# Start-up and tail rework of the split-fp32 MoE kernel: finer first loads, gate coefficients broadcast through a K=1 matmul, a two-bank final output, and engine programs emitted without a Block

A Trainium2 kernel in raw Bass, reviewed for correctness before it was run.

## The reference

~~~python
import numpy as np
import jax
import jax.numpy as jnp
def _softmax(x, axis=-1):
    return jax.nn.softmax(x, axis=axis)
def _gelu(x):
    return jax.nn.gelu(x, approximate=True)
def _silu(x):
    return jax.nn.silu(x)
def _sigmoid(x):
    return jax.nn.sigmoid(x)
def _layernorm(x, axis=-1, eps=1e-05):
    m = jnp.mean(x, axis=axis, keepdims=True)
    v = jnp.var(x, axis=axis, keepdims=True)
    return (x - m) / jnp.sqrt(v + eps)
def _scatter_add(tgt, idx, src, axis=0):
    return tgt.at[idx].add(src)
def _segment_sum(src, seg, n):
    return jax.ops.segment_sum(src, seg, n)
kernel_name = 'mk_cond_resid_d1_seqx_r8_4de8da'
def setup_inputs(seed: int=0):
    np.random.seed(seed)
    _w = jnp.asarray
    def _rec_inputs():
        import jax
        import jax.numpy as jnp
        _rk = jax.random.key(seed)
        x = -0.0005207 + 1.001 * jax.random.normal(jax.random.fold_in(_rk, 1), (8, 128, 128), jnp.float32)
        _lenS = 128 - jax.random.randint(jax.random.fold_in(_rk, 7), (8,), 0, max(1, 128 // 4) + 1, jnp.int32)
        _lenS2 = 128 - jax.random.randint(jax.random.fold_in(_rk, 8), (8,), 0, max(1, 128 // 4) + 1, jnp.int32)
        fside_Bx8_0 = jax.random.uniform(jax.random.fold_in(_rk, 11), (8, 8), jnp.float32, 0.0, 0.556406)
        condB_sharedgateprob = jax.random.uniform(jax.random.fold_in(_rk, 12), (8,), jnp.float32, 0.0, 0.794948)
        return (x, fside_Bx8_0, condB_sharedgateprob)
    x, fside_Bx8_0, condB_sharedgateprob = _rec_inputs()
    def _L0_cond_setup():
        import jax, jax.numpy as jnp
        import numpy as np
        E, B, S, D, F = (8, 2, 128, 128, 512)
        key = jax.random.key(seed)
        ks = jax.random.split(key, 9)
        sc_d = 1.0 / np.sqrt(D)
        sc_f = 1.0 / np.sqrt(F)
        hidden_states = jax.random.normal(ks[0], (B, S, D), dtype=jnp.float32)
        gating_probs = jax.nn.softmax(jax.random.normal(ks[1], (B, E), dtype=jnp.float32), axis=-1)
        shared_gate_prob = jax.nn.sigmoid(jax.random.normal(ks[2], (B, 1), dtype=jnp.float32))
        Wg = jax.random.normal(ks[3], (E, D, F), dtype=jnp.float32) * sc_d
        Wu = jax.random.normal(ks[4], (E, D, F), dtype=jnp.float32) * sc_d
        Wd = jax.random.normal(ks[5], (E, F, D), dtype=jnp.float32) * sc_f
        Sg = jax.random.normal(ks[6], (D, F), dtype=jnp.float32) * sc_d
        Su = jax.random.normal(ks[7], (D, F), dtype=jnp.float32) * sc_d
        Sd = jax.random.normal(ks[8], (F, D), dtype=jnp.float32) * sc_f
        return {'hidden_states': hidden_states, 'gating_probs': gating_probs, 'shared_gate_prob': shared_gate_prob, 'Wg': Wg, 'Wu': Wu, 'Wd': Wd, 'Sg': Sg, 'Su': Su, 'Sd': Sd}
    _L0_cond_all = _L0_cond_setup()
    _L0_cond_in = {k: v for k, v in _L0_cond_all.items() if k in ('Wg', 'Wu', 'Wd', 'Sg', 'Su', 'Sd')}
    del _L0_cond_all
    return {'x': x, 'fside_Bx8_0': fside_Bx8_0, 'condB_sharedgateprob': condB_sharedgateprob, 'L0_cond_Wg': _L0_cond_in['Wg'], 'L0_cond_Wu': _L0_cond_in['Wu'], 'L0_cond_Wd': _L0_cond_in['Wd'], 'L0_cond_Sg': _L0_cond_in['Sg'], 'L0_cond_Su': _L0_cond_in['Su'], 'L0_cond_Sd': _L0_cond_in['Sd']}
def reference(x, fside_Bx8_0, condB_sharedgateprob, L0_cond_Wg, L0_cond_Wu, L0_cond_Wd, L0_cond_Sg, L0_cond_Su, L0_cond_Sd):
    import jax
    import jax.numpy as jnp
    def _L0_cond_ref(hidden_states, gating_probs, shared_gate_prob, Wg, Wu, Wd, Sg, Su, Sd):
        import jax, jax.numpy as jnp
        import numpy as np
        E, B, S, D, F = (8, 2, 128, 128, 512)
        h = hidden_states
        g = jnp.einsum('bsd,edf->ebsf', h, Wg)
        u = jnp.einsum('bsd,edf->ebsf', h, Wu)
        expert_outs = jnp.einsum('ebsf,efd->ebsd', jax.nn.silu(g) * u, Wd)
        expert_output = jnp.einsum('be,ebsd->bsd', gating_probs, expert_outs)
        shared = jnp.einsum('bsf,fd->bsd', jax.nn.silu(h @ Sg) * (h @ Su), Sd)
        sg = shared_gate_prob[:, :, None]
        return (1.0 - sg) * expert_output + sg * shared
    x = x + _L0_cond_ref(x, fside_Bx8_0, condB_sharedgateprob[:, None], L0_cond_Wg, L0_cond_Wu, L0_cond_Wd, L0_cond_Sg, L0_cond_Su, L0_cond_Sd)
    return x
_drawn_inputs = setup_inputs
def setup_inputs(seed=0):
    import zlib
    import numpy as np
    out = dict(_drawn_inputs(seed))
    spreads = {}
    factors = {}
    for name, (base, spread) in spreads.items():
        noise = np.random.default_rng([zlib.crc32(name.encode()), seed]).standard_normal(out[name].shape)
        drawn = base * np.exp(spread * noise) if base else spread * noise
        out[name] = jnp.asarray(drawn.astype(out[name].dtype))
    for name, factor in factors.items():
        out[name] = (out[name] * factor).astype(out[name].dtype)
    return out
~~~

## The kernel before

This version passed the check below.

~~~python
from contextlib import ExitStack
import concourse.bass as bass
from concourse import mybir
FP32 = mybir.dt.float32
FP32R = mybir.dt.float32r
BF16 = mybir.dt.bfloat16
ALU = mybir.AluOpType
ACT = mybir.ActivationFunctionType
P = 128
HALVES = 2
LAG = 2
BANKS = 2
HB = 4
BLK = 32
NAT = [(0, 0), (0, 1), (1, 0), (2, 0)]
GATE, UP, DOWN = range(3)
DMA = 16
WARM_UP = 5
def build(nc, x, gates, shared_gate, Wg, Wu, Wd, Sg, Su, Sd, out):
    B, S, D = x.shape
    E, _, F = Wg.shape
    assert S == P and D == P and F % P == 0
    NF = F // P
    UNITS = NF * HALVES
    HBATCH = B // HALVES
    N = HBATCH * S
    NQ = N // P
    PER = P // HBATCH
    HALF_N = N // 2
    HALF_Q = NQ // 2
    MID = (E - 2) // 2
    LAST = (E + 1) * UNITS - 1
    PREPARE = [("slice", 0), ("half", 0)] + [("slice", n) for n in range(1, NF)] + [("half", 1)]
    assert E % 2 == 0 and NF == 4 and UNITS % HB == 0 and UNITS % BANKS == 0 and NQ == 4
    assert LAG == BANKS and HB > LAG and UNITS == LAG + len(PREPARE)
    ctx = ExitStack()
    with ctx:
        def sbuf(name, shape, dtype):
            return ctx.enter_context(nc.sbuf_tensor(name, shape, dtype))
        def sem(name):
            return ctx.enter_context(nc.semaphore(name))
        x_nat = sbuf("x_nat", [P, HALVES, NQ, D], FP32)
        x_t = sbuf("x_t", [P, HALVES, N], FP32)
        x_hi = sbuf("x_hi", [P, HALVES, N], FP32R)
        x_lo = sbuf("x_lo", [P, HALVES, N], FP32R)
        xs = sbuf("xs", [P, HALVES, N], FP32)
        xs_hi = [sbuf(f"xs_hi{i}", [P, HALVES, N], FP32R) for i in range(2)]
        xs_lo = [sbuf(f"xs_lo{i}", [P, HALVES, N], FP32R) for i in range(2)]
        w_raw = [sbuf(f"w_raw{i}", [P, 3, NF, P], FP32) for i in range(2)]
        w_hi = [sbuf(f"w_hi{i}", [P, 3, NF, P], FP32R) for i in range(2)]
        w_lo = [sbuf(f"w_lo{i}", [P, 3, NF, P], FP32R) for i in range(2)]
        silu = [sbuf(f"silu{i}", [P, N], FP32) for i in range(BANKS)]
        h_hi = [sbuf(f"h_hi{i}", [P, N], FP32R) for i in range(HB)]
        h_lo = [sbuf(f"h_lo{i}", [P, N], FP32R) for i in range(HB)]
        h_last = sbuf("h_last", [P, N], FP32)
        gates_sb = sbuf("gates_sb", [P, B, E], FP32)
        sg_sb = sbuf("sg_sb", [P, B], FP32)
        not_sg = sbuf("not_sg", [P, B], FP32)
        coef = sbuf("coef", [P, E, B], FP32)
        ident = sbuf("ident", [P, P], FP32)
        zeros = sbuf("zeros", [P, N], BF16)
        table = sbuf("table", [P, 1], FP32)
        base_t = sbuf("base_t", [P, HALVES, N], FP32)
        y_t = sbuf("y_t", [P, HALVES, N], FP32)
        y_blk = sbuf("y_blk", [P, N], FP32)
        out_sb = sbuf("out_sb", [P, NQ, D], FP32)
        def banks(name, n):
            return [ctx.enter_context(nc.psum_tensor(f"{name}{i}", [P, N], FP32)) for i in range(n)]
        y_ps = banks("y_ps", HALVES)
        g_ps = banks("g_ps", BANKS)
        u_ps = banks("u_ps", BANKS)
        h_ps = banks("h_ps", BANKS)
        first_ps = [y_ps[0], h_ps[0]]
        nat_ps = [g_ps[1], u_ps[0], y_ps[0]]
        x_loaded = [sem(f"x_loaded{h}") for h in range(HALVES)]
        sg_loaded = sem("sg_loaded")
        gates_loaded = sem("gates_loaded")
        first_w_loaded = [sem(f"first_w_loaded{k}") for k in range(3)]
        w_loaded = [sem(f"w_loaded{i}") for i in range(2)]
        zeros_set = sem("zeros_set")
        ident_zeroed = sem("ident_zeroed")
        ident_built = sem("ident_built")
        one_minus = sem("one_minus")
        coef_ready = sem("coef_ready")
        x_transposed = sem("x_transposed")
        x_hi_done = sem("x_hi_done")
        x_lo_done = sem("x_lo_done")
        x_t_done = sem("x_t_done")
        first_act_hi = sem("first_act_hi")
        first_dve_hi = sem("first_dve_hi")
        first_dve_lo = sem("first_dve_lo")
        first_pool_lo = sem("first_pool_lo")
        base_scaled = sem("base_scaled")
        base_done = sem("base_done")
        xs_done = sem("xs_done")
        xs_hi_done = sem("xs_hi_done")
        xs_lo_done = sem("xs_lo_done")
        w_hi_done = sem("w_hi_done")
        w_lo_done = sem("w_lo_done")
        gate_done = sem("gate_done")
        up_done = sem("up_done")
        silu_done = sem("silu_done")
        hidden_done = sem("hidden_done")
        h_hi_done = sem("h_hi_done")
        h_lo_done = sem("h_lo_done")
        down_done = sem("down_done")
        y0_ready = sem("y0_ready")
        y0_turned = sem("y0_turned")
        y1_ready = sem("y1_ready")
        nat_done = sem("nat_done")
        nat_copied = [sem(f"nat_copied{p}") for p in range(3)]
        blocks_stored = [sem(f"blocks_stored{c}") for c in range(P // BLK)]
        out_stored = [sem(f"out_stored{k}") for k in range(2)]
        x_view = x.rearrange("b s d -> (b s) d").rearrange("(h p q) d -> h p q d", h=HALVES, q=NQ)
        out_view = out.rearrange("b s d -> (b s) d").rearrange("(h p q) d -> h p q d", h=HALVES, q=NQ)
        def in_slices(w):
            return w.rearrange("d (n j) -> d n j", j=P)
        def in_rows(w):
            return w.rearrange("(n p) d -> p n d", p=P)
        def f32(t):
            return t.bitcast(FP32)
        def tokens(t):
            return t.rearrange("p (q b r) -> p q b r", q=NQ, b=HBATCH)
        def by_batch(c):
            return c.unsqueeze(1).unsqueeze(3).to_broadcast([P, NQ, HBATCH, PER])
        block = ctx.enter_context(nc.Block())
        @block.sync
        def _(sp):
            sp.dma_start(x_nat[:, 0, :, :], x_view[0]).then_inc(x_loaded[0], DMA)
            sp.dma_start(w_raw[0][:, GATE, :, :], in_slices(Sg)).then_inc(first_w_loaded[GATE], DMA)
            sp.dma_start(w_raw[0][:, UP, :, :], in_slices(Su)).then_inc(first_w_loaded[UP], DMA)
            sp.dma_start(x_nat[:, 1, :, :], x_view[1]).then_inc(x_loaded[1], DMA)
            sp.dma_start(w_raw[0][:, DOWN, :, :], in_rows(Sd)).then_inc(first_w_loaded[DOWN], DMA)
            def load_expert(r, buf):
                sp.dma_start(w_raw[buf][:, GATE, :, :], in_slices(Wg[r])).then_inc(w_loaded[buf], DMA)
                sp.dma_start(w_raw[buf][:, UP, :, :], in_slices(Wu[r])).then_inc(w_loaded[buf], DMA)
                sp.dma_start(w_raw[buf][:, DOWN, :, :], in_rows(Wd[r])).then_inc(w_loaded[buf], DMA)
            sp.dma_start(sg_sb[:, :], shared_gate.partition_broadcast(P)).then_inc(sg_loaded, DMA)
            sp.dma_start(gates_sb[:, :, :], gates.partition_broadcast(P)).then_inc(gates_loaded, DMA)
            load_expert(0, 1)
            sp.wait_ge(first_act_hi, 2)
            sp.wait_ge(first_dve_hi, 3)
            sp.wait_ge(first_dve_lo, 1)
            sp.wait_ge(first_pool_lo, 5)
            load_expert(1, 0)
            with sp.Fori(0, E // 2 - 1) as i:
                sp.wait_ge(w_lo_done, 2 * NF * i + NF)
                load_expert(2 * i + 2, 1)
                sp.wait_ge(w_lo_done, 2 * NF * i + 2 * NF)
                load_expert(2 * i + 3, 0)
            sp.wait_ge(y0_turned, 1)
            for c in range(P // BLK):
                to = out_view[0][:, :, c * BLK:(c + 1) * BLK].rearrange("(s j) q d -> j q s d", j=BLK)
                sp.dma_start(to, y_blk[c * BLK:(c + 1) * BLK, :].rearrange("j (q s d) -> j q s d", q=NQ, d=BLK))\
                  .then_inc(blocks_stored[c], DMA)
            sp.wait_ge(nat_copied[0], 1)
            sp.dma_start(out_view[1][:, 0:HALF_Q, :], out_sb[:, 0:HALF_Q, :]).then_inc(out_stored[0], DMA)
            for c in range(P // BLK):
                sp.wait_ge(blocks_stored[c], DMA)
            sp.wait_ge(out_stored[0], DMA)
            sp.wait_ge(out_stored[1], DMA)
        @block.gpsimd
        def _(pool):
            pool.memset(ident[:, :], 0.0).then_inc(ident_zeroed, 1)
            pool.wait_ge(ident_zeroed, 1)
            pool.affine_select(out=ident[:, :], in_=ident[:, :], compare_op=ALU.not_equal, fill=1.0,
                               base=0, pattern=[[-1, P]], channel_multiplier=1).then_inc(ident_built, 1)
            def first_lo(k, n, m):
                pool.tensor_tensor(w_lo[0][:, k, n:m, :], w_raw[0][:, k, n:m, :],
                                   f32(w_hi[0][:, k, n:m, :]), ALU.subtract).then_inc(first_pool_lo, 1)
            pool.wait_ge(first_act_hi, 1)
            first_lo(GATE, 2, 4)
            pool.wait_ge(first_act_hi, 2)
            first_lo(UP, 0, 2)
            pool.wait_ge(first_dve_hi, 2)
            first_lo(UP, 2, 4)
            pool.wait_ge(first_dve_hi, 3)
            first_lo(DOWN, 0, 1)
            first_lo(DOWN, 1, 4)
            def whole_tokens(h):
                pool.wait_ge(x_hi_done, h + 2)
                pool.wait_ge(x_lo_done, h + 2)
                pool.tensor_tensor(x_t[:, h, :], f32(x_hi[:, h, :]), f32(x_lo[:, h, :]), ALU.add)\
                    .then_inc(x_t_done, 1)
            def prepare(e, buf, halves_before, slices_before, first=False):
                for h in range(HALVES):
                    if first:
                        whole_tokens(h)
                        pool.wait_ge(x_t_done, h + 1)
                    else:
                        pool.wait_ge(xs_hi_done, halves_before - HALVES + h + 1)
                        pool.wait_ge(xs_lo_done, halves_before - HALVES + h + 1)
                    c = coef[:, e - 1, h * HBATCH:(h + 1) * HBATCH]
                    pool.tensor_tensor(tokens(xs[:, h, :]), tokens(x_t[:, h, :]), by_batch(c), ALU.mult)\
                        .then_inc(xs_done, 1)
                def slice_lo(n):
                    pool.wait_ge(w_hi_done, slices_before + n + 1)
                    pool.tensor_tensor(w_lo[buf][:, :, n, :], w_raw[buf][:, :, n, :],
                                       f32(w_hi[buf][:, :, n, :]), ALU.subtract).then_inc(w_lo_done, 1)
                def half_lo(h):
                    pool.wait_ge(xs_hi_done, halves_before + h + 1)
                    pool.tensor_tensor(xs_lo[buf][:, h, :], xs[:, h, :], f32(xs_hi[buf][:, h, :]),
                                       ALU.subtract).then_inc(xs_lo_done, 1)
                for kind, n in PREPARE:
                    (slice_lo if kind == "slice" else half_lo)(n)
            pool.wait_ge(coef_ready, 1)
            prepare(1, 1, 0, 0, first=True)
            with pool.Fori(0, E // 2 - 1) as i:
                for q in range(2):
                    prepare(2 * i + 2 + q, q, 2 * HALVES * i + HALVES * (q + 1),
                            2 * NF * i + NF * (q + 1))
            prepare(E, 0, HALVES * (E - 1), NF * (E - 1))
            for h in range(HALVES):
                pool.wait_ge(base_scaled, h + 1)
                pool.tensor_tensor(base_t[:, h, :], base_t[:, h, :], x_t[:, h, :], ALU.add)\
                    .then_inc(base_done, 1)
        @block.scalar
        def _(act):
            act.wait_ge(zeros_set, 1)
            act.activation(table[:, :], zeros[:, 0:1], ACT.Silu)
            def first_hi(k, n, m):
                act.wait_ge(first_w_loaded[k], DMA)
                act.activation(w_hi[0][:, k, n:m, :], w_raw[0][:, k, n:m, :], ACT.Copy)\
                   .then_inc(first_act_hi, 1)
            for i in range(2):
                act.wait_ge(x_transposed, i + 1)
                act.activation(x_hi[:, 0, i * HALF_N:(i + 1) * HALF_N], first_ps[i][:, 0:HALF_N], ACT.Copy)\
                   .then_inc(x_hi_done, 1)
            first_hi(GATE, 2, 4)
            first_hi(UP, 0, 2)
            def second_x_hi():
                act.wait_ge(x_transposed, 3)
                act.activation(x_hi[:, 1, :], y_ps[1][:, :], ACT.Copy).then_inc(x_hi_done, 1)
            def xs_hi_half(h, buf, halves_before):
                act.wait_ge(xs_done, halves_before + h + 1)
                act.activation(xs_hi[buf][:, h, :], xs[:, h, :], ACT.Copy).then_inc(xs_hi_done, 1)
            def w_hi_slice(n, buf, loads):
                act.wait_ge(w_loaded[buf], 3 * DMA * loads)
                act.activation(w_hi[buf][:, :, n, :], w_raw[buf][:, :, n, :], ACT.Copy)\
                   .then_inc(w_hi_done, 1)
            def silu_of(n, k):
                act.wait_ge(gate_done, n + 1)
                act.activation(silu[k % BANKS][:, :], g_ps[k % BANKS][:, :], ACT.Silu)\
                   .then_inc(silu_done, 1)
            def hidden_hi(n, k):
                act.wait_ge(hidden_done, n + 1)
                act.activation(h_hi[k % HB][:, :], h_ps[k % BANKS][:, :], ACT.Copy)\
                   .then_inc(h_hi_done, 1)
            def split_next(k, buf, halves_before, loads):
                kind, n = PREPARE[k - LAG]
                if kind == "slice":
                    w_hi_slice(n, buf, loads)
                else:
                    xs_hi_half(n, buf, halves_before)
            def routed_units(base, nxt):
                for k in range(UNITS):
                    silu_of(base + k, k)
                    if nxt is not None and k == LAG:
                        act.wait_ge(down_done, base)
                    if nxt is not None and k >= LAG:
                        split_next(k, *nxt)
                    if nxt is not None or k < UNITS - 1:
                        hidden_hi(base + k, k)
            for k in range(BANKS):
                silu_of(k, k)
            hidden_hi(0, 0)
            second_x_hi()
            hidden_hi(1, 1)
            for k in range(BANKS, UNITS):
                silu_of(k, k)
                split_next(k, 1, 0, 1)
                hidden_hi(k, k)
            with act.Fori(0, E // 2 - 1) as i:
                base = 2 * UNITS * i + UNITS
                routed_units(base, (0, 2 * HALVES * i + HALVES, i + 1))
                routed_units(base + UNITS, (1, 2 * HALVES * i + 2 * HALVES, i + 2))
            routed_units((E - 1) * UNITS, (0, (E - 1) * HALVES, E // 2))
            routed_units(E * UNITS, None)
            act.wait_ge(nat_done, 1)
            act.activation(out_sb[:, 0:HALF_Q, :],
                           nat_ps[0][:, 0:HALF_N].rearrange("p (q d) -> p q d", q=HALF_Q), ACT.Copy)\
               .then_inc(nat_copied[0], 1)
            act.wait_ge(nat_done, 3)
            act.activation(out_sb[:, NQ - 1, :], nat_ps[2][:, 0:D], ACT.Copy).then_inc(nat_copied[2], 1)
            act.wait_ge(nat_copied[1], 1)
            act.wait_ge(nat_copied[2], 1)
            act.dma_start(out_view[1][:, HALF_Q:NQ, :], out_sb[:, HALF_Q:NQ, :]).then_inc(out_stored[1], DMA)
        @block.vector
        def _(dve):
            dve.memset(zeros[:, :], 0.0).then_inc(zeros_set, 1)
            def first_hi(k, n, m):
                dve.tensor_copy(w_hi[0][:, k, n:m, :], w_raw[0][:, k, n:m, :]).then_inc(first_dve_hi, 1)
            dve.wait_ge(first_w_loaded[GATE], DMA)
            first_hi(GATE, 0, 2)
            dve.wait_ge(first_dve_hi, 1)
            dve.tensor_tensor(w_lo[0][:, GATE, 0:2, :], w_raw[0][:, GATE, 0:2, :],
                              f32(w_hi[0][:, GATE, 0:2, :]), ALU.subtract).then_inc(first_dve_lo, 1)
            for i in range(2):
                cols = slice(i * HALF_N, (i + 1) * HALF_N)
                dve.wait_ge(x_hi_done, i + 1)
                dve.tensor_tensor(x_lo[:, 0, cols], first_ps[i][:, 0:HALF_N], f32(x_hi[:, 0, cols]),
                                  ALU.subtract).then_inc(x_lo_done, 1)
            dve.wait_ge(first_w_loaded[UP], DMA)
            first_hi(UP, 2, 4)
            dve.wait_ge(first_w_loaded[DOWN], DMA)
            first_hi(DOWN, 0, 4)
            def hidden(n, k, first=False, to=None):
                dve.wait_ge(silu_done, n + 1)
                dve.wait_ge(up_done, n + 1)
                if not first:
                    dve.wait_ge(h_lo_done, n - BANKS + 1)
                dve.tensor_tensor((to or h_ps[k % BANKS])[:, :], silu[k % BANKS][:, :], u_ps[k % BANKS][:, :],
                                  ALU.mult).then_inc(hidden_done, 1)
            def hidden_lo(n, k):
                dve.wait_ge(h_hi_done, n + 1)
                dve.tensor_tensor(h_lo[k % HB][:, :], h_ps[k % BANKS][:, :], f32(h_hi[k % HB][:, :]),
                                  ALU.subtract).then_inc(h_lo_done, 1)
            def scale_base(h):
                dve.wait_ge(down_done, NF * (h + 1))
                c = sg_sb[:, h * HBATCH:(h + 1) * HBATCH]
                dve.tensor_tensor(tokens(base_t[:, h, :]), tokens(y_ps[h][:, :]), by_batch(c), ALU.mult)\
                   .then_inc(base_scaled, 1)
            hidden(0, 0, first=True)
            hidden(1, 1, first=True)
            hidden_lo(0, 0)
            dve.wait_ge(x_hi_done, 3)
            dve.tensor_tensor(x_lo[:, 1, :], y_ps[1][:, :], f32(x_hi[:, 1, :]), ALU.subtract)\
               .then_inc(x_lo_done, 1)
            dve.wait_ge(sg_loaded, DMA)
            dve.tensor_scalar(not_sg[:, :], sg_sb[:, :], -1.0, 1.0, ALU.mult, ALU.add)\
               .then_inc(one_minus, 1)
            dve.wait_ge(gates_loaded, DMA)
            dve.wait_ge(one_minus, 1)
            dve.tensor_tensor(coef[:, :, :].rearrange("p e b -> p b e"), gates_sb[:, :, :],
                              not_sg[:, :].unsqueeze(2).to_broadcast([P, B, E]), ALU.mult)\
               .then_inc(coef_ready, 1)
            for k in range(2, UNITS):
                hidden(k, k)
                hidden_lo(k - 1, k - 1)
            for k in range(UNITS):
                hidden(UNITS + k, k)
                hidden_lo(UNITS + k - 1, (k - 1) % UNITS)
                if k == 0:
                    scale_base(0)
                if k == 3:
                    scale_base(1)
            with dve.Fori(2, E) as e:
                for k in range(UNITS):
                    hidden(UNITS * e + k, k)
                    hidden_lo(UNITS * e + k - 1, (k - 1) % UNITS)
            for k in range(UNITS - 1):
                hidden(UNITS * E + k, k)
                hidden_lo(UNITS * E + k - 1, (k - 1) % UNITS)
                if k == NF + 1:
                    dve.wait_ge(down_done, LAST + 1 - NF)
                    dve.wait_ge(base_done, 1)
                    dve.tensor_tensor(y_t[:, 0, :], y_ps[0][:, :], base_t[:, 0, :], ALU.add)\
                       .then_inc(y0_ready, 1)
                if k == NF + 2:
                    dve.wait_ge(y0_ready, 1)
                    dve.transpose(y_blk[:, :], y_t[:, 0, :]).then_inc(y0_turned, 1)
            hidden_lo(LAST - 1, UNITS - 2)
            hidden(LAST, UNITS - 1, to=h_last)
            dve.wait_ge(down_done, LAST)
            dve.wait_ge(base_done, 2)
            for i in range(2):
                cols = slice(i * HALF_N, (i + 1) * HALF_N)
                dve.tensor_tensor(y_t[:, 1, cols], y_ps[1][:, cols], base_t[:, 1, cols], ALU.add)\
                   .then_inc(y1_ready, 1)
            dve.wait_ge(nat_done, 2)
            dve.tensor_copy(out_sb[:, HALF_Q, :], nat_ps[1][:, 0:D]).then_inc(nat_copied[1], 1)
        @block.tensor
        def _(pe):
            def warm(cols):
                pe.matmul(u_ps[1][:, 0:cols], zeros[:, 0:P], zeros[:, 0:cols], start=True, stop=True)
            pe.wait_ge(zeros_set, 1)
            for _ in range(WARM_UP):
                warm(N)
            warm(HALF_N)
            pe.wait_ge(ident_built, 1)
            def down(n, k, buf, begin=False):
                f, h = k % NF, k // NF
                hi, lo = w_hi[buf][:, DOWN, f, :], w_lo[buf][:, DOWN, f, :]
                pe.wait_ge(h_hi_done, n + 1)
                pe.matmul(y_ps[h][:, :], lo, h_hi[k % HB][:, :], start=begin, stop=False,
                          skip_group_check=True)
                pe.matmul(y_ps[h][:, :], hi, h_hi[k % HB][:, :], start=False, stop=False,
                          skip_group_check=True)
                pe.wait_ge(h_lo_done, n + 1)
                pe.matmul(y_ps[h][:, :], hi, h_lo[k % HB][:, :], start=False,
                          stop=f == NF - 1, skip_group_check=True)\
                  .then_inc(down_done, 1)
            pe.wait_ge(x_loaded[0], DMA)
            for i in range(2):
                for q in range(HALF_Q):
                    last = pe.transpose(first_ps[i][:, q * P:(q + 1) * P], x_nat[:, 0, i * HALF_Q + q, :],
                                        ident[:, :])
                last.then_inc(x_transposed, 1)
            warm(HALF_N)
            pe.wait_ge(first_dve_hi, 1)
            for i in range(2):
                cols = slice(i * HALF_N, (i + 1) * HALF_N)
                pe.wait_ge(x_hi_done, i + 1)
                for f in range(BANKS):
                    pe.matmul(g_ps[f][:, cols], w_hi[0][:, GATE, f, :], x_hi[:, 0, cols], start=i == 0,
                              stop=False, skip_group_check=True)
            pe.wait_ge(first_dve_lo, 1)
            for f in range(BANKS):
                pe.matmul(g_ps[f][:, :], w_lo[0][:, GATE, f, :], x_hi[:, 0, :], start=False, stop=False,
                          skip_group_check=True)
            pe.wait_ge(x_lo_done, 2)
            for f in range(BANKS):
                pe.matmul(g_ps[f][:, :], w_hi[0][:, GATE, f, :], x_lo[:, 0, :], start=False, stop=True,
                          skip_group_check=True).then_inc(gate_done, 1)
            pe.wait_ge(first_act_hi, 2)
            for f in range(BANKS):
                pe.matmul(u_ps[f][:, :], w_hi[0][:, UP, f, :], x_hi[:, 0, :], start=True, stop=False,
                          skip_group_check=True)
            for f in range(BANKS):
                pe.matmul(u_ps[f][:, :], w_hi[0][:, UP, f, :], x_lo[:, 0, :], start=False, stop=False,
                          skip_group_check=True)
            pe.wait_ge(first_pool_lo, 2)
            for f in range(BANKS):
                pe.matmul(u_ps[f][:, :], w_lo[0][:, UP, f, :], x_hi[:, 0, :], start=False, stop=True,
                          skip_group_check=True).then_inc(up_done, 1)
            pe.wait_ge(x_loaded[1], DMA)
            for q in range(NQ):
                last = pe.transpose(y_ps[1][:, q * P:(q + 1) * P], x_nat[:, 1, q, :], ident[:, :])
            last.then_inc(x_transposed, 1)
            for k in range(BANKS, UNITS):
                f, h = k % NF, k // NF
                g, u = g_ps[k % BANKS], u_ps[k % BANKS]
                if k == NF:
                    pe.wait_ge(x_hi_done, 3)
                    pe.wait_ge(x_lo_done, 3)
                pe.wait_ge(silu_done, k - BANKS + 1)
                pe.wait_ge(first_act_hi, 1)
                pe.matmul(g[:, :], w_hi[0][:, GATE, f, :], x_hi[:, h, :], start=True, stop=False)
                pe.matmul(g[:, :], w_hi[0][:, GATE, f, :], x_lo[:, h, :], start=False, stop=False)
                pe.wait_ge(first_pool_lo, 1)
                pe.matmul(g[:, :], w_lo[0][:, GATE, f, :], x_hi[:, h, :], start=False, stop=True)\
                  .then_inc(gate_done, 1)
                pe.wait_ge(hidden_done, k - BANKS + 1)
                pe.wait_ge(first_dve_hi, 2)
                pe.matmul(u[:, :], w_hi[0][:, UP, f, :], x_hi[:, h, :], start=True, stop=False)
                pe.matmul(u[:, :], w_hi[0][:, UP, f, :], x_lo[:, h, :], start=False, stop=False)
                pe.wait_ge(first_pool_lo, 3)
                pe.matmul(u[:, :], w_lo[0][:, UP, f, :], x_hi[:, h, :], start=False, stop=True)\
                  .then_inc(up_done, 1)
                pe.wait_ge(first_dve_hi, 3)
                pe.wait_ge(first_pool_lo, 4 if k == BANKS else 5)
                down(k - LAG, k - LAG, 0, begin=(k - LAG) % NF == 0)
            def routed_expert(base, buf, halves_before, slices_before, first=False):
                for k in range(UNITS):
                    f, h = k % NF, k // NF
                    g, u = g_ps[k % BANKS], u_ps[k % BANKS]
                    if h == 0:
                        pe.wait_ge(w_lo_done, slices_before + f + 1)
                    if f == 0:
                        pe.wait_ge(xs_lo_done, halves_before + h + 1)
                    pe.wait_ge(silu_done, base + k - BANKS + 1)
                    hi, lo = w_hi[buf][:, GATE, f, :], w_lo[buf][:, GATE, f, :]
                    pe.matmul(g[:, :], hi, x_hi[:, h, :], start=True, stop=False)
                    pe.matmul(g[:, :], hi, x_lo[:, h, :], start=False, stop=False)
                    pe.matmul(g[:, :], lo, x_hi[:, h, :], start=False, stop=True).then_inc(gate_done, 1)
                    pe.wait_ge(hidden_done, base + k - BANKS + 1)
                    hi, lo = w_hi[buf][:, UP, f, :], w_lo[buf][:, UP, f, :]
                    pe.matmul(u[:, :], hi, xs_hi[buf][:, h, :], start=True, stop=False)
                    pe.matmul(u[:, :], hi, xs_lo[buf][:, h, :], start=False, stop=False)
                    pe.matmul(u[:, :], lo, xs_hi[buf][:, h, :], start=False, stop=True)\
                      .then_inc(up_done, 1)
                    begin = first and k >= LAG and (k - LAG) % NF == 0
                    if begin:
                        pe.wait_ge(base_scaled, (k - LAG) // NF + 1)
                    down(base + k - LAG, (k - LAG) % UNITS, buf if k >= LAG else 1 - buf, begin=begin)
            routed_expert(UNITS, 1, 0, 0, first=True)
            with pe.Fori(0, MID) as i:
                for q in range(2):
                    routed_expert(2 * UNITS * i + UNITS * (q + 2), q,
                                  2 * HALVES * i + HALVES * (q + 1), 2 * NF * i + NF * (q + 1))
            routed_expert(E * UNITS, 0, HALVES * (E - 1), NF * (E - 1))
            down(LAST - 1, UNITS - 2, 0)
            pe.wait_ge(hidden_done, LAST + 1)
            def natural(q):
                bank, at = NAT[q]
                pe.matmul(nat_ps[bank][:, at * D:(at + 1) * D], h_last[:, q * P:(q + 1) * P],
                          w_raw[0][:, DOWN, NF - 1, :], start=at == 0, stop=False, skip_group_check=True)
            def rest(q):
                bank, at = NAT[q]
                return pe.matmul(nat_ps[bank][:, at * D:(at + 1) * D], y_t[:, 1, q * P:(q + 1) * P], ident[:, :],
                                 start=False, stop=True, is_transpose=True, skip_group_check=True)
            natural(0)
            natural(1)
            natural(2)
            pe.wait_ge(y1_ready, 1)
            rest(0)
            rest(1).then_inc(nat_done, 1)
            pe.wait_ge(y0_ready, 1)
            natural(3)
            pe.wait_ge(y1_ready, 2)
            rest(2).then_inc(nat_done, 1)
            rest(3).then_inc(nat_done, 1)
_INS = ["x", "fside_Bx8_0", "condB_sharedgateprob", "L0_cond_Wg", "L0_cond_Wu", "L0_cond_Wd",
        "L0_cond_Sg", "L0_cond_Su", "L0_cond_Sd"]
def kernel(**inputs):
    import numpy as _np
    import concourse.bacc as _bacc
    from concourse import mybir as _mybir
    from concourse.bass_utils import run_bass_kernel_spmd as _run
    nc = _bacc.Bacc("TRN2", target_bir_lowering=False, num_devices=1)
    arrays, args = {}, []
    for name in _INS:
        a = _np.ascontiguousarray(inputs[name])
        arrays[f"in_{name}"] = a
        args.append(nc.dram_tensor(f"in_{name}", a.shape, _mybir.dt.from_np(a.dtype),
                                   kind="ExternalInput").ap())
    shape = arrays["in_x"].shape
    out = nc.dram_tensor("out", shape, _mybir.dt.float32, kind="ExternalOutput").ap()
    build(nc, *args, out)
    r = _run(nc, [arrays], core_ids=[0])
    return r.results[0]["out"]
~~~

## The change

The change shortens the head and tail of the kernel. The first token and weight loads are split in two so that transposes and weight splitting can start on half the data. The gate coefficients are computed on one partition and spread to all 128 by a ones-row matmul, in place of two broadcast DMAs. The scalar engine copies the first token half directly out of PSUM, the last output tiles use two banks instead of three, and each engine's program is emitted directly on `nc.<engine>` with no surrounding Block.

~~~diff
--- before.py
+++ after.py
@@ -11,12 +11,12 @@
 LAG = 2
 BANKS = 2
 HB = 4
 BLK = 32
-NAT = [(0, 0), (0, 1), (1, 0), (2, 0)]
 GATE, UP, DOWN = range(3)
 DMA = 16
-WARM_UP = 5
+WARM_UP = 4
+WARM_BETWEEN = 3
 def build(nc, x, gates, shared_gate, Wg, Wu, Wd, Sg, Su, Sd, out):
     B, S, D = x.shape
     E, _, F = Wg.shape
     assert S == P and D == P and F % P == 0
@@ -52,14 +52,15 @@
         silu = [sbuf(f"silu{i}", [P, N], FP32) for i in range(BANKS)]
         h_hi = [sbuf(f"h_hi{i}", [P, N], FP32R) for i in range(HB)]
         h_lo = [sbuf(f"h_lo{i}", [P, N], FP32R) for i in range(HB)]
         h_last = sbuf("h_last", [P, N], FP32)
-        gates_sb = sbuf("gates_sb", [P, B, E], FP32)
-        sg_sb = sbuf("sg_sb", [P, B], FP32)
-        not_sg = sbuf("not_sg", [P, B], FP32)
-        coef = sbuf("coef", [P, E, B], FP32)
+        gates_row = sbuf("gates_row", [1, B, E], FP32)
+        not_sg = sbuf("not_sg", [1, B], FP32)
+        row = sbuf("row", [1, E + 1, B], FP32)
+        ones = sbuf("ones", [1, P], FP32)
+        coef = sbuf("coef", [P, E + 1, B], FP32)
         ident = sbuf("ident", [P, P], FP32)
-        zeros = sbuf("zeros", [P, N], BF16)
+        zeros = sbuf("zeros", [P, P], BF16)
         table = sbuf("table", [P, 1], FP32)
         base_t = sbuf("base_t", [P, HALVES, N], FP32)
         y_t = sbuf("y_t", [P, HALVES, N], FP32)
         y_blk = sbuf("y_blk", [P, N], FP32)
@@ -70,18 +71,23 @@
         g_ps = banks("g_ps", BANKS)
         u_ps = banks("u_ps", BANKS)
         h_ps = banks("h_ps", BANKS)
         first_ps = [y_ps[0], h_ps[0]]
-        nat_ps = [g_ps[1], u_ps[0], y_ps[0]]
-        x_loaded = [sem(f"x_loaded{h}") for h in range(HALVES)]
+        nat_ps = [g_ps[1], u_ps[0]]
+        first_x_loaded = [sem(f"first_x_loaded{i}") for i in range(2)]
+        second_x_loaded = sem("second_x_loaded")
         sg_loaded = sem("sg_loaded")
         gates_loaded = sem("gates_loaded")
-        first_w_loaded = [sem(f"first_w_loaded{k}") for k in range(3)]
+        first_w_loaded = [[sem(f"first_w_loaded{k}_{i}") for i in range(2)] for k in (GATE, UP)]
+        first_down_loaded = sem("first_down_loaded")
         w_loaded = [sem(f"w_loaded{i}") for i in range(2)]
         zeros_set = sem("zeros_set")
         ident_zeroed = sem("ident_zeroed")
         ident_built = sem("ident_built")
         one_minus = sem("one_minus")
+        ones_set = sem("ones_set")
+        row_ready = sem("row_ready")
+        row_spread = sem("row_spread")
         coef_ready = sem("coef_ready")
         x_transposed = sem("x_transposed")
         x_hi_done = sem("x_hi_done")
         x_lo_done = sem("x_lo_done")
@@ -107,9 +113,9 @@
         y0_ready = sem("y0_ready")
         y0_turned = sem("y0_turned")
         y1_ready = sem("y1_ready")
         nat_done = sem("nat_done")
-        nat_copied = [sem(f"nat_copied{p}") for p in range(3)]
+        nat_copied = [sem(f"nat_copied{p}") for p in range(2)]
         blocks_stored = [sem(f"blocks_stored{c}") for c in range(P // BLK)]
         out_stored = [sem(f"out_stored{k}") for k in range(2)]
         x_view = x.rearrange("b s d -> (b s) d").rearrange("(h p q) d -> h p q d", h=HALVES, q=NQ)
         out_view = out.rearrange("b s d -> (b s) d").rearrange("(h p q) d -> h p q d", h=HALVES, q=NQ)
@@ -122,22 +128,26 @@
         def tokens(t):
             return t.rearrange("p (q b r) -> p q b r", q=NQ, b=HBATCH)
         def by_batch(c):
             return c.unsqueeze(1).unsqueeze(3).to_broadcast([P, NQ, HBATCH, PER])
-        block = ctx.enter_context(nc.Block())
-        @block.sync
-        def _(sp):
-            sp.dma_start(x_nat[:, 0, :, :], x_view[0]).then_inc(x_loaded[0], DMA)
-            sp.dma_start(w_raw[0][:, GATE, :, :], in_slices(Sg)).then_inc(first_w_loaded[GATE], DMA)
-            sp.dma_start(w_raw[0][:, UP, :, :], in_slices(Su)).then_inc(first_w_loaded[UP], DMA)
-            sp.dma_start(x_nat[:, 1, :, :], x_view[1]).then_inc(x_loaded[1], DMA)
-            sp.dma_start(w_raw[0][:, DOWN, :, :], in_rows(Sd)).then_inc(first_w_loaded[DOWN], DMA)
+        def sync_program(sp):
+            def load_tokens(i):
+                some = slice(i * HALF_Q, (i + 1) * HALF_Q)
+                sp.dma_start(x_nat[:, 0, some, :], x_view[0][:, some, :]).then_inc(first_x_loaded[i], DMA)
+            def load_slices(k, w, i):
+                some = slice(i * NF // 2, (i + 1) * NF // 2)
+                sp.dma_start(w_raw[0][:, k, some, :], in_slices(w)[:, some, :]).then_inc(first_w_loaded[k][i], DMA)
+            load_tokens(0)
+            load_slices(GATE, Sg, 0)
+            load_tokens(1)
+            load_slices(GATE, Sg, 1)
+            load_slices(UP, Su, 0)
+            load_slices(UP, Su, 1)
+            sp.dma_start(x_nat[:, 1, :, :], x_view[1]).then_inc(second_x_loaded, DMA)
             def load_expert(r, buf):
                 sp.dma_start(w_raw[buf][:, GATE, :, :], in_slices(Wg[r])).then_inc(w_loaded[buf], DMA)
                 sp.dma_start(w_raw[buf][:, UP, :, :], in_slices(Wu[r])).then_inc(w_loaded[buf], DMA)
                 sp.dma_start(w_raw[buf][:, DOWN, :, :], in_rows(Wd[r])).then_inc(w_loaded[buf], DMA)
-            sp.dma_start(sg_sb[:, :], shared_gate.partition_broadcast(P)).then_inc(sg_loaded, DMA)
-            sp.dma_start(gates_sb[:, :, :], gates.partition_broadcast(P)).then_inc(gates_loaded, DMA)
             load_expert(0, 1)
             sp.wait_ge(first_act_hi, 2)
             sp.wait_ge(first_dve_hi, 3)
             sp.wait_ge(first_dve_lo, 1)
@@ -158,36 +168,36 @@
             for c in range(P // BLK):
                 sp.wait_ge(blocks_stored[c], DMA)
             sp.wait_ge(out_stored[0], DMA)
             sp.wait_ge(out_stored[1], DMA)
-        @block.gpsimd
-        def _(pool):
+        def gpsimd_program(pool):
             pool.memset(ident[:, :], 0.0).then_inc(ident_zeroed, 1)
             pool.wait_ge(ident_zeroed, 1)
             pool.affine_select(out=ident[:, :], in_=ident[:, :], compare_op=ALU.not_equal, fill=1.0,
                                base=0, pattern=[[-1, P]], channel_multiplier=1).then_inc(ident_built, 1)
             def first_lo(k, n, m):
                 pool.tensor_tensor(w_lo[0][:, k, n:m, :], w_raw[0][:, k, n:m, :],
                                    f32(w_hi[0][:, k, n:m, :]), ALU.subtract).then_inc(first_pool_lo, 1)
             pool.wait_ge(first_act_hi, 1)
+            first_lo(UP, 0, 2)
+            pool.wait_ge(first_act_hi, 2)
             first_lo(GATE, 2, 4)
-            pool.wait_ge(first_act_hi, 2)
-            first_lo(UP, 0, 2)
             pool.wait_ge(first_dve_hi, 2)
             first_lo(UP, 2, 4)
             pool.wait_ge(first_dve_hi, 3)
             first_lo(DOWN, 0, 1)
             first_lo(DOWN, 1, 4)
-            def whole_tokens(h):
-                pool.wait_ge(x_hi_done, h + 2)
-                pool.wait_ge(x_lo_done, h + 2)
-                pool.tensor_tensor(x_t[:, h, :], f32(x_hi[:, h, :]), f32(x_lo[:, h, :]), ALU.add)\
+            def second_whole_tokens():
+                pool.wait_ge(x_hi_done, 3)
+                pool.wait_ge(x_lo_done, 3)
+                pool.tensor_tensor(x_t[:, 1, :], f32(x_hi[:, 1, :]), f32(x_lo[:, 1, :]), ALU.add)\
                     .then_inc(x_t_done, 1)
             def prepare(e, buf, halves_before, slices_before, first=False):
                 for h in range(HALVES):
                     if first:
-                        whole_tokens(h)
-                        pool.wait_ge(x_t_done, h + 1)
+                        if h == 1:
+                            second_whole_tokens()
+                        pool.wait_ge(x_t_done, h + 2)
                     else:
                         pool.wait_ge(xs_hi_done, halves_before - HALVES + h + 1)
                         pool.wait_ge(xs_lo_done, halves_before - HALVES + h + 1)
                     c = coef[:, e - 1, h * HBATCH:(h + 1) * HBATCH]
@@ -213,22 +223,30 @@
             for h in range(HALVES):
                 pool.wait_ge(base_scaled, h + 1)
                 pool.tensor_tensor(base_t[:, h, :], base_t[:, h, :], x_t[:, h, :], ALU.add)\
                     .then_inc(base_done, 1)
-        @block.scalar
-        def _(act):
+        def scalar_program(act):
+            act.dma_start(row[:, E, :], shared_gate.partition_broadcast(1)).then_inc(sg_loaded, DMA)
+            act.dma_start(gates_row[:, :, :], gates.partition_broadcast(1)).then_inc(gates_loaded, DMA)
             act.wait_ge(zeros_set, 1)
             act.activation(table[:, :], zeros[:, 0:1], ACT.Silu)
+            act.dma_start(w_raw[0][:, DOWN, :, :], in_rows(Sd)).then_inc(first_down_loaded, DMA)
             def first_hi(k, n, m):
-                act.wait_ge(first_w_loaded[k], DMA)
+                act.wait_ge(first_w_loaded[k][n // 2], DMA)
                 act.activation(w_hi[0][:, k, n:m, :], w_raw[0][:, k, n:m, :], ACT.Copy)\
                    .then_inc(first_act_hi, 1)
             for i in range(2):
                 act.wait_ge(x_transposed, i + 1)
                 act.activation(x_hi[:, 0, i * HALF_N:(i + 1) * HALF_N], first_ps[i][:, 0:HALF_N], ACT.Copy)\
                    .then_inc(x_hi_done, 1)
+            def first_x_t(i):
+                act.wait_ge(x_lo_done, i + 1)
+                act.activation(x_t[:, 0, i * HALF_N:(i + 1) * HALF_N], first_ps[i][:, 0:HALF_N], ACT.Copy)\
+                   .then_inc(x_t_done, 1)
+            first_hi(UP, 0, 2)
             first_hi(GATE, 2, 4)
-            first_hi(UP, 0, 2)
+            first_x_t(0)
+            first_x_t(1)
             def second_x_hi():
                 act.wait_ge(x_transposed, 3)
                 act.activation(x_hi[:, 1, :], y_ps[1][:, :], ACT.Copy).then_inc(x_hi_done, 1)
             def xs_hi_half(h, buf, halves_before):
@@ -275,35 +293,43 @@
                 routed_units(base, (0, 2 * HALVES * i + HALVES, i + 1))
                 routed_units(base + UNITS, (1, 2 * HALVES * i + 2 * HALVES, i + 2))
             routed_units((E - 1) * UNITS, (0, (E - 1) * HALVES, E // 2))
             routed_units(E * UNITS, None)
-            act.wait_ge(nat_done, 1)
-            act.activation(out_sb[:, 0:HALF_Q, :],
-                           nat_ps[0][:, 0:HALF_N].rearrange("p (q d) -> p q d", q=HALF_Q), ACT.Copy)\
-               .then_inc(nat_copied[0], 1)
-            act.wait_ge(nat_done, 3)
-            act.activation(out_sb[:, NQ - 1, :], nat_ps[2][:, 0:D], ACT.Copy).then_inc(nat_copied[2], 1)
+            act.wait_ge(nat_done, 2)
+            act.activation(out_sb[:, HALF_Q:NQ, :],
+                           nat_ps[1][:, 0:HALF_N].rearrange("p (q d) -> p q d", q=HALF_Q), ACT.Copy)\
+               .then_inc(nat_copied[1], 1)
             act.wait_ge(nat_copied[1], 1)
-            act.wait_ge(nat_copied[2], 1)
             act.dma_start(out_view[1][:, HALF_Q:NQ, :], out_sb[:, HALF_Q:NQ, :]).then_inc(out_stored[1], DMA)
-        @block.vector
-        def _(dve):
+        def vector_program(dve):
             dve.memset(zeros[:, :], 0.0).then_inc(zeros_set, 1)
+            dve.memset(ones[:, :], 1.0).then_inc(ones_set, 1)
+            dve.wait_ge(sg_loaded, DMA)
+            dve.tensor_scalar(not_sg[:, :], row[:, E, :], -1.0, 1.0, ALU.mult, ALU.add)\
+               .then_inc(one_minus, 1)
             def first_hi(k, n, m):
                 dve.tensor_copy(w_hi[0][:, k, n:m, :], w_raw[0][:, k, n:m, :]).then_inc(first_dve_hi, 1)
-            dve.wait_ge(first_w_loaded[GATE], DMA)
+            dve.wait_ge(first_w_loaded[GATE][0], DMA)
             first_hi(GATE, 0, 2)
             dve.wait_ge(first_dve_hi, 1)
             dve.tensor_tensor(w_lo[0][:, GATE, 0:2, :], w_raw[0][:, GATE, 0:2, :],
                               f32(w_hi[0][:, GATE, 0:2, :]), ALU.subtract).then_inc(first_dve_lo, 1)
+            dve.wait_ge(gates_loaded, DMA)
+            dve.wait_ge(one_minus, 1)
+            dve.tensor_tensor(row[:, 0:E, :].rearrange("p e b -> p b e"), gates_row[:, :, :],
+                              not_sg[:, :].unsqueeze(2).to_broadcast([1, B, E]), ALU.mult)\
+               .then_inc(row_ready, 1)
             for i in range(2):
                 cols = slice(i * HALF_N, (i + 1) * HALF_N)
                 dve.wait_ge(x_hi_done, i + 1)
                 dve.tensor_tensor(x_lo[:, 0, cols], first_ps[i][:, 0:HALF_N], f32(x_hi[:, 0, cols]),
                                   ALU.subtract).then_inc(x_lo_done, 1)
-            dve.wait_ge(first_w_loaded[UP], DMA)
+            dve.wait_ge(first_w_loaded[UP][1], DMA)
             first_hi(UP, 2, 4)
-            dve.wait_ge(first_w_loaded[DOWN], DMA)
+            dve.wait_ge(row_spread, 1)
+            dve.tensor_copy(coef[:, :, :], y_ps[1][:, 0:(E + 1) * B].rearrange("p (e b) -> p e b", b=B))\
+               .then_inc(coef_ready, 1)
+            dve.wait_ge(first_down_loaded, DMA)
             first_hi(DOWN, 0, 4)
             def hidden(n, k, first=False, to=None):
                 dve.wait_ge(silu_done, n + 1)
                 dve.wait_ge(up_done, n + 1)
@@ -316,25 +342,18 @@
                 dve.tensor_tensor(h_lo[k % HB][:, :], h_ps[k % BANKS][:, :], f32(h_hi[k % HB][:, :]),
                                   ALU.subtract).then_inc(h_lo_done, 1)
             def scale_base(h):
                 dve.wait_ge(down_done, NF * (h + 1))
-                c = sg_sb[:, h * HBATCH:(h + 1) * HBATCH]
+                c = coef[:, E, h * HBATCH:(h + 1) * HBATCH]
                 dve.tensor_tensor(tokens(base_t[:, h, :]), tokens(y_ps[h][:, :]), by_batch(c), ALU.mult)\
                    .then_inc(base_scaled, 1)
+            dve.wait_ge(x_t_done, 2)
             hidden(0, 0, first=True)
             hidden(1, 1, first=True)
             hidden_lo(0, 0)
             dve.wait_ge(x_hi_done, 3)
             dve.tensor_tensor(x_lo[:, 1, :], y_ps[1][:, :], f32(x_hi[:, 1, :]), ALU.subtract)\
                .then_inc(x_lo_done, 1)
-            dve.wait_ge(sg_loaded, DMA)
-            dve.tensor_scalar(not_sg[:, :], sg_sb[:, :], -1.0, 1.0, ALU.mult, ALU.add)\
-               .then_inc(one_minus, 1)
-            dve.wait_ge(gates_loaded, DMA)
-            dve.wait_ge(one_minus, 1)
-            dve.tensor_tensor(coef[:, :, :].rearrange("p e b -> p b e"), gates_sb[:, :, :],
-                              not_sg[:, :].unsqueeze(2).to_broadcast([P, B, E]), ALU.mult)\
-               .then_inc(coef_ready, 1)
             for k in range(2, UNITS):
                 hidden(k, k)
                 hidden_lo(k - 1, k - 1)
             for k in range(UNITS):
@@ -366,14 +385,16 @@
             for i in range(2):
                 cols = slice(i * HALF_N, (i + 1) * HALF_N)
                 dve.tensor_tensor(y_t[:, 1, cols], y_ps[1][:, cols], base_t[:, 1, cols], ALU.add)\
                    .then_inc(y1_ready, 1)
-            dve.wait_ge(nat_done, 2)
-            dve.tensor_copy(out_sb[:, HALF_Q, :], nat_ps[1][:, 0:D]).then_inc(nat_copied[1], 1)
-        @block.tensor
-        def _(pe):
+            dve.wait_ge(nat_done, 1)
+            dve.tensor_copy(out_sb[:, 0:HALF_Q, :],
+                            nat_ps[0][:, 0:HALF_N].rearrange("p (q d) -> p q d", q=HALF_Q))\
+               .then_inc(nat_copied[0], 1)
+        def tensor_program(pe):
             def warm(cols):
-                pe.matmul(u_ps[1][:, 0:cols], zeros[:, 0:P], zeros[:, 0:cols], start=True, stop=True)
+                pe.matmul(u_ps[1][:, 0:cols], zeros[:, :],
+                          zeros[:, :].unsqueeze(1).to_broadcast([P, cols // P, P]), start=True, stop=True)
             pe.wait_ge(zeros_set, 1)
             for _ in range(WARM_UP):
                 warm(N)
             warm(HALF_N)
@@ -389,42 +410,49 @@
                 pe.wait_ge(h_lo_done, n + 1)
                 pe.matmul(y_ps[h][:, :], hi, h_lo[k % HB][:, :], start=False,
                           stop=f == NF - 1, skip_group_check=True)\
                   .then_inc(down_done, 1)
-            pe.wait_ge(x_loaded[0], DMA)
             for i in range(2):
+                pe.wait_ge(first_x_loaded[i], DMA)
                 for q in range(HALF_Q):
                     last = pe.transpose(first_ps[i][:, q * P:(q + 1) * P], x_nat[:, 0, i * HALF_Q + q, :],
                                         ident[:, :])
                 last.then_inc(x_transposed, 1)
-            warm(HALF_N)
+                if i == 0:
+                    for _ in range(WARM_BETWEEN):
+                        warm(HALF_N)
             pe.wait_ge(first_dve_hi, 1)
             for i in range(2):
                 cols = slice(i * HALF_N, (i + 1) * HALF_N)
                 pe.wait_ge(x_hi_done, i + 1)
                 for f in range(BANKS):
                     pe.matmul(g_ps[f][:, cols], w_hi[0][:, GATE, f, :], x_hi[:, 0, cols], start=i == 0,
                               stop=False, skip_group_check=True)
-            pe.wait_ge(first_dve_lo, 1)
-            for f in range(BANKS):
-                pe.matmul(g_ps[f][:, :], w_lo[0][:, GATE, f, :], x_hi[:, 0, :], start=False, stop=False,
-                          skip_group_check=True)
+                pe.wait_ge(first_dve_lo, 1)
+                for f in range(BANKS):
+                    pe.matmul(g_ps[f][:, cols], w_lo[0][:, GATE, f, :], x_hi[:, 0, cols], start=False,
+                              stop=False, skip_group_check=True)
+            pe.wait_ge(ones_set, 1)
+            pe.wait_ge(row_ready, 1)
+            pe.matmul(y_ps[1][:, 0:(E + 1) * B], ones[:, :], row[:, :, :].rearrange("p e b -> p (e b)"), start=True,
+                      stop=True).then_inc(row_spread, 1)
             pe.wait_ge(x_lo_done, 2)
             for f in range(BANKS):
                 pe.matmul(g_ps[f][:, :], w_hi[0][:, GATE, f, :], x_lo[:, 0, :], start=False, stop=True,
                           skip_group_check=True).then_inc(gate_done, 1)
-            pe.wait_ge(first_act_hi, 2)
+            pe.wait_ge(first_act_hi, 1)
             for f in range(BANKS):
                 pe.matmul(u_ps[f][:, :], w_hi[0][:, UP, f, :], x_hi[:, 0, :], start=True, stop=False,
                           skip_group_check=True)
             for f in range(BANKS):
                 pe.matmul(u_ps[f][:, :], w_hi[0][:, UP, f, :], x_lo[:, 0, :], start=False, stop=False,
                           skip_group_check=True)
-            pe.wait_ge(first_pool_lo, 2)
+            pe.wait_ge(first_pool_lo, 1)
             for f in range(BANKS):
                 pe.matmul(u_ps[f][:, :], w_lo[0][:, UP, f, :], x_hi[:, 0, :], start=False, stop=True,
                           skip_group_check=True).then_inc(up_done, 1)
-            pe.wait_ge(x_loaded[1], DMA)
+            pe.wait_ge(second_x_loaded, DMA)
+            pe.wait_ge(coef_ready, 1)
             for q in range(NQ):
                 last = pe.transpose(y_ps[1][:, q * P:(q + 1) * P], x_nat[:, 1, q, :], ident[:, :])
             last.then_inc(x_transposed, 1)
             for k in range(BANKS, UNITS):
@@ -433,12 +461,12 @@
                 if k == NF:
                     pe.wait_ge(x_hi_done, 3)
                     pe.wait_ge(x_lo_done, 3)
                 pe.wait_ge(silu_done, k - BANKS + 1)
-                pe.wait_ge(first_act_hi, 1)
+                pe.wait_ge(first_act_hi, 2)
                 pe.matmul(g[:, :], w_hi[0][:, GATE, f, :], x_hi[:, h, :], start=True, stop=False)
                 pe.matmul(g[:, :], w_hi[0][:, GATE, f, :], x_lo[:, h, :], start=False, stop=False)
-                pe.wait_ge(first_pool_lo, 1)
+                pe.wait_ge(first_pool_lo, 2)
                 pe.matmul(g[:, :], w_lo[0][:, GATE, f, :], x_hi[:, h, :], start=False, stop=True)\
                   .then_inc(gate_done, 1)
                 pe.wait_ge(hidden_done, k - BANKS + 1)
                 pe.wait_ge(first_dve_hi, 2)
@@ -448,8 +476,10 @@
                 pe.matmul(u[:, :], w_lo[0][:, UP, f, :], x_hi[:, h, :], start=False, stop=True)\
                   .then_inc(up_done, 1)
                 pe.wait_ge(first_dve_hi, 3)
                 pe.wait_ge(first_pool_lo, 4 if k == BANKS else 5)
+                if k == LAG:
+                    pe.wait_ge(x_t_done, 1)
                 down(k - LAG, k - LAG, 0, begin=(k - LAG) % NF == 0)
             def routed_expert(base, buf, halves_before, slices_before, first=False):
                 for k in range(UNITS):
                     f, h = k % NF, k // NF
@@ -481,26 +511,26 @@
             routed_expert(E * UNITS, 0, HALVES * (E - 1), NF * (E - 1))
             down(LAST - 1, UNITS - 2, 0)
             pe.wait_ge(hidden_done, LAST + 1)
             def natural(q):
-                bank, at = NAT[q]
+                bank, at = q // HALF_Q, q % HALF_Q
                 pe.matmul(nat_ps[bank][:, at * D:(at + 1) * D], h_last[:, q * P:(q + 1) * P],
                           w_raw[0][:, DOWN, NF - 1, :], start=at == 0, stop=False, skip_group_check=True)
             def rest(q):
-                bank, at = NAT[q]
+                bank, at = q // HALF_Q, q % HALF_Q
                 return pe.matmul(nat_ps[bank][:, at * D:(at + 1) * D], y_t[:, 1, q * P:(q + 1) * P], ident[:, :],
                                  start=False, stop=True, is_transpose=True, skip_group_check=True)
-            natural(0)
-            natural(1)
-            natural(2)
-            pe.wait_ge(y1_ready, 1)
-            rest(0)
-            rest(1).then_inc(nat_done, 1)
-            pe.wait_ge(y0_ready, 1)
-            natural(3)
-            pe.wait_ge(y1_ready, 2)
-            rest(2).then_inc(nat_done, 1)
-            rest(3).then_inc(nat_done, 1)
+            for q in range(NQ):
+                natural(q)
+            for i in range(2):
+                pe.wait_ge(y1_ready, i + 1)
+                rest(i * HALF_Q)
+                rest(i * HALF_Q + 1).then_inc(nat_done, 1)
+        sync_program(nc.sync)
+        gpsimd_program(nc.gpsimd)
+        scalar_program(nc.scalar)
+        vector_program(nc.vector)
+        tensor_program(nc.tensor)
 _INS = ["x", "fside_Bx8_0", "condB_sharedgateprob", "L0_cond_Wg", "L0_cond_Wu", "L0_cond_Wd",
         "L0_cond_Sg", "L0_cond_Su", "L0_cond_Sd"]
 def kernel(**inputs):
     import numpy as _np
~~~

## The check

The check is the build for the chip, then a run in the instruction-level simulator with its race detector on. The run must end, and the outputs must be finite and agree with the reference within bounds. The ways it can end:

A. it passes
B. a data race: two accesses to the same memory (SBUF, PSUM or DRAM) that nothing orders, a PSUM bank conflict among them
C. a semaphore race: a wait that different increments can meet, or an increment or clear that is not ordered with a wait and can change what the wait sees
D. deadlock or hang: instructions wait on each other for ever, whether the build finds the cycle, the simulator stops, or the run times out
E. NaN or inf turns up in an output or on the way
F. wrong values: finite, but they differ from the reference by more than the check allows
G. a read of memory that was never written or still holds another tile's data, or an access out of bounds
H. the build refuses the kernel: no space, an operand or instruction that the hardware rules do not allow, or a check of the builder such as low-precision accumulation
I. the chip stops the program with an error

## The review, before the run

**PSUM reuse at the start**
- `y_ps[0]` and `h_ps[0]` (`first_ps`) gain a third reader, `first_x_t` on the scalar engine.
- Each copy waits `x_lo_done, i + 1`, so the vector engine's read of that bank is finished first. The two engines never share the bank, which the Trainium skill's PSUM page would count as a collision even for read against read.
- `y_ps[0]` is next written by `down(0, …, begin=True)`, behind `if k == LAG: pe.wait_ge(x_t_done, 1)`.
- `h_ps[0]` is next written by `hidden(0, 0, first=True)`, behind `dve.wait_ge(x_t_done, 2)`. Both are closed.

**`y_ps[1]` for the coefficients**
- The tensor engine writes columns 0:72 after `ones_set` and `row_ready`.
- The vector engine copies them after `row_spread`. The second-half transposes wait `coef_ready, 1`.
- `row[:, E, :]` arrives by DMA. The vector engine waits `sg_loaded` before `not_sg`, so `row_ready` carries that ordering to the tensor engine.
- `scale_base` reads `coef`, which the same engine wrote, with no direct wait. It does wait on `down_done`, and the tensor engine passes `coef_ready` before any `down`, so a semaphore chain orders the read.

**Counts**
- `first_act_hi` is now 1 = UP 0:2 and 2 = GATE 2:4.
- `first_pool_lo` is 1 = UP 0:2, 2 = GATE 2:4, 3 = UP 2:4, then 4 and 5 = DOWN.
- Every tensor-engine wait was renumbered to match: first up group 1 and 1, later gates 2 and 2, later ups 3.
- `x_t_done` gets 1 and 2 from the scalar engine and 3 from Pool. Pool increments only after its own wait for 2, so no wait can be met by the wrong increment.
- `nat_done` reaches 2, with waits of 1 (vector) and 2 (scalar).
- Each split first load has its own semaphore, indexed `[k][n // 2]` correctly. No use of `x_loaded`, `sg_sb`, `NAT` or `nat_copied[2]` is left.

**Buffer `w_raw[0]`**
Expert 1's load still waits 2, 3, 1 and 5 on the first-split semaphores. The DOWN load, now on the scalar queue, is covered because `first_dve_hi` 3 follows `first_down_loaded`.

**Deadlock**
- The scalar engine does both copies into `x_hi[:, 0]`, the two weight splits and both `first_x_t` copies before any `silu_of`. These need only transposes, loads and `x_lo_done`.
- The vector engine's `row_spread` wait needs the tensor engine to pass `first_dve_lo`, `x_hi_done` 2 and `row_ready`, all earlier in the vector or scalar program. No cycle.

**Accumulation flags**
- On `g_ps[f]`, `start=i == 0` clears the bank once. Columns 256:512 then overwrite on clear bits. The low and `x_lo` terms accumulate.
- In the tail, `natural(2)` starts `u_ps[0]` and `natural(3)` writes its untouched columns with `start=False`. This is the pattern bank 0 already used.
- Both tail banks are free after `hidden_done, LAST + 1`, since that increment follows the last silu and the last up read. Banks read by vector and scalar at the end differ.

**Shapes and numerics**
- The coefficient write through `"p e b -> p b e"` gives `row[e, b] = gates[b, e] * not_sg[b]`. The ones matmul has one product per output, so it adds no summation error.
- `x_t` half 0 is now the transposed x itself rather than hi plus lo.
- `zeros` is 128 columns, fully set before use. The warm matmul reads it as `[P, cols // P, P]` with step 0 against a flat output. Element counts agree (512 and 256).

**Least trusted place**
The least trusted place is the removal of `nc.Block()`. `Fori` on four engines now runs outside it, and any barrier at its entry or exit is gone. Every cross-engine dependency in the kernel is ordered by semaphores, some through a chain, and the sync engine still waits for all four block stores and both `out_stored`, so no data depends on the exit barrier. What remains is whether the builder accepts per-engine loops there, and whether any builder-made constant (such as a Silu bias) was ordered only by the Block. The flat-versus-3D warm operand is a smaller builder risk.

Chances: A 80%, B 5%, C 2%, D 4%, E 1%, F 2%, G 1%, H 4%, I 1%.

Forecast: A

## The result

The version passed the check. It also gave the right result on a Trainium2 chip.

## Why

The version passed with the race detector on and was right on a chip. No run with a wait left out is shown, so the role of each line below is read from the code. What each slip would have done is not run.

**`y_ps[1]` as a carrier for the coefficients.** The bank now has three uses at the start.
- The tensor engine writes columns 0:72, the vector engine copies them to `coef`, and the tensor engine then transposes the second token half over them.
- `dve.wait_ge(row_spread, 1)` orders the first pair. `pe.wait_ge(coef_ready, 1)` before the transposes orders the second.
- The neighbouring waits do not cover the copy: `first_act_hi` and `first_pool_lo` come from other engines, which had not waited for the copy when they made those increments. Without `coef_ready`, the transposes could have overwritten the columns during the copy.

**`first_ps` and its new reader.** `first_x_t` reads `y_ps[0]` and `h_ps[0]` again.
- `act.wait_ge(x_lo_done, i + 1)` puts it after the vector engine's read of the same bank.
- The next writers wait `pe.wait_ge(x_t_done, 1)` and `dve.wait_ge(x_t_done, 2)`.
- Both writers also sit behind later scalar work, through `h_hi_done` and `silu_done`. Whether the explicit waits are strictly needed is not settled.

**Renumbered counts.** The scalar engine now splits UP 0:2 before GATE 2:4, so value 1 of `first_act_hi` and of `first_pool_lo` means UP and value 2 means GATE.
- The first up group was lowered to 1 and 1, and the later gate units were raised to 2 and 2.
- Had only the first been changed, the gate matmul at k = 2 could have read `w_lo[0][:, GATE, 2, :]` before Pool wrote it. The matching `w_hi` slice is also covered by the `silu_done` wait, since the scalar engine writes it before its first silu.
- `x_t_done` has two producers. Pool adds its third increment only after waiting for 2, so it cannot stand in for a scalar one.

**Split loads.** Each half has its own semaphore, as in `first_w_loaded[k][i]`. The Trainium skill's page "DMA: Bandwidth & Descriptors" says that when two loads in flight share one semaphore, a wait for the first can pass before that load has fully landed, because the second load's early increments fill the count. One shared semaphore with a wait for 16 would have had that fault.

**Accumulation.** `start=i == 0` clears each `g_ps` bank once.
- Columns 256:512 then land on clear bits, and the later full-width `x_lo` matmul adds everywhere.
- Starting again at i = 1 would have cleared the bits of columns 0:256, and the `x_lo` term would have replaced their sums.

**The tail.** Outputs 0 and 1 share `g_ps[1]`; outputs 2 and 3 share `u_ps[0]`.
- `nat_done` 1 comes after both parts of the first bank, so the vector engine can copy it while the tensor engine writes the other.
- The old `y0_ready` wait on the tensor engine guarded `y_ps[0]`, which the tail no longer writes.
- `pe.wait_ge(hidden_done, LAST + 1)` follows the last silu, the final reader of `g_ps[1]`, and the product of unit `LAST - 1`, the final reader of `u_ps[0]`; the last product itself reads `u_ps[1]`.

**No Block.** The pass shows that the builder takes `Fori` on the bare engines and that nothing checked relied on the Block. The final waits on `blocks_stored` and `out_stored` stayed in `sync_program`. The evidence does not say what the Block would have added, and no times are shown, so the intended saving is unmeasured here.

## On a chip

The check's race detector looks for PSUM bank conflicts, but a simulator pass is not a run on the chip, where the Trainium skill's page "PSUM — Partial Sum Buffer" says a bank collision can return wrong data. Here the chip gave the right result, so no such fault showed; the number of chip runs and their times are not shown.

## The review in hindsight

The forecast was right. The deciding step was tracing the reused banks by their next writer: "The second-half transposes wait `coef_ready, 1`" for `y_ps[1]`, and the two `x_t_done` waits for `first_ps`. The recount of `first_act_hi` and `first_pool_lo` after the UP and GATE swap closed the other likely fault.

There is one small error. The review says "`Fori` on four engines now runs outside it", but the code has it on all five: `sp.Fori`, `pool.Fori`, `act.Fori`, `dve.Fori` and `pe.Fori`. The argument does not change.

The Block removal was rightly named as the place of least trust, since nothing printed shows what the builder does there. The result settles that it is accepted.

## What to carry to other kernels

When a change swaps the order of two producers on one counting semaphore, write down what each value now means and recheck every wait on every engine. When a bank gains a short extra use or a new reader, find the next writer of that bank and every other engine that touches it, and check for a wait that orders each. Where a wait is for one split half of a load alone, give each half its own semaphore, and where accumulations on disjoint columns are open together in one bank and 32-partition quadrant, check that no matmul after the first one there sets start until all of them are finished.
